# A change to a kernel

A Trainium2 kernel in Tile for eight cores. Each change is traced through the code before it is run; then its result is given, and at the end why.

## The inputs

From the reference program:

~~~python
kernel_name = 'mk_decoder_postln_d1_seqx_r4_1c490b'
~~~

The reference program's inputs, by name, type and shape, before any split over the cores:

~~~text
x: bfloat16 [16, 256, 512]
fside_S2_0: bfloat16 [256]
ctx_2048: bfloat16 [16, 256, 512]
L0_attn_w_norm: bfloat16 [512]
L0_attn_W_in: bfloat16 [2576, 512]
L0_attn_w_conv: bfloat16 [1024, 1, 4]
L0_attn_dt_bias: bfloat16 [16]
L0_attn_A_log: bfloat16 [16]
L0_attn_W_h2i: bfloat16 [1024, 16]
L0_attn_W_out: bfloat16 [512, 1024]
L0_xattn_k: bfloat16 [32, 512]
L0_ffn_W: bfloat16 [512, 512]
L0_ffn_b: bfloat16 [512]
L0_ffn_lora_A: bfloat16 [8, 16, 512]
L0_ffn_lora_B: bfloat16 [8, 512, 16]
L0_ffn_gate_w: bfloat16 [8, 512]
L0_ffn_gate_b: bfloat16 [8]
~~~

## The kernel

This version passes the check below.

~~~python
import numpy as np
import ml_dtypes
import concourse.tile as tile
import concourse.bass as bass
from concourse import mybir
from concourse.libnrt import TRN2_NUM_CORES_PER_NODE, PhysicalAddress, get_dma_mask_from_physical, logical_to_physical_core_id
BF = mybir.dt.bfloat16
F32 = mybir.dt.float32
U16 = mybir.dt.uint16
ALU = mybir.AluOpType
ACT = mybir.ActivationFunctionType
N_CORES = 8
def _gather_plan(node_id_4):
    phys = [logical_to_physical_core_id(lg, node_id_4, trn_type="TRN2") for lg in range(TRN2_NUM_CORES_PER_NODE)]
    plan = {}
    bits = lambda first, rs: sum(get_dma_mask_from_physical(phys[first + r], phys[first]).bit_count() for r in rs)
    for lg, ps in enumerate(phys):
        first = lg - lg % N_CORES
        pd = phys[first]
        total = (bits(first, range(1, 4)), bits(first, range(4, N_CORES)))
        plan[ps] = (lg % N_CORES, pd, get_dma_mask_from_physical(ps, pd), total)
    return plan
def input_shard_spec():
    ax = ("core_a", "core_b", "hbm")
    return {"x": (ax, None, None), "ctx_2048": (ax, None, None)}
def _const_table():
    I = np.eye(128)
    J = I[::-1]
    bo = np.kron(np.eye(8), np.kron(np.ones((8, 8)), np.eye(2)))
    sel16 = np.zeros((128, 256))
    for h in range(16):
        sel16[h, h * 16:(h + 1) * 16] = 1.0
    selx = np.zeros((128, 8, 16))
    for c in range(8):
        selx[:64, c, 2 * c] = 1.0 / 64
        selx[64:, c, 2 * c + 1] = 1.0 / 64
    selT = np.zeros((128, 2, 128))
    for p in range(128):
        for t in range(2):
            selT[p, t, t * 8 + p // 16::32] = 1.0
    t = np.concatenate([I, selx.reshape(128, -1), selT.reshape(128, -1), J, bo, 2 * I, sel16, np.repeat(I, 2, axis=1)], axis=1)
    return t.astype(ml_dtypes.bfloat16)
def kernel(tc, ins, outs):
    nc = tc.nc
    out = outs[0]
    x_d, ctx_d = ins["x"], ins["ctx_2048"]
    tabn = _const_table()
    ncol = tabn.shape[1]
    tab_d = nc.inline_tensor(tabn, name="ctab")
    iota_d = nc.inline_tensor(np.tile(np.arange(8, dtype=np.float32), (128, 1)), name="iota8")
    kpad_d = nc.dram_tensor("kpad", [32, 640], BF)
    import contextlib
    es = contextlib.ExitStack()
    with es:
        wp = es.enter_context(tc.sbuf_pool(name="w", bufs=1))
        ps = es.enter_context(tc.psum_pool(name="ps", bufs=1))
        BUFS = dict(pj=3, cv=2, acc=2, tr=1)
        TAG = dict(pbc="pj", pxi="pj", pz="pj", pdt="pj", pcv="cv", pyi00="acc", pyi02="cv", pyi10="cv", pyi12="pj", pga="cv", pxt="tr", ptx="acc", pc="acc", pr="acc", pw="acc", pwarm="acc", pxm="cv", pgr="cv", py="tr", pdr="cv", pgk="acc",
                   pY="pj", pt4="acc", pt32="cv", pr1="acc", pr2="cv", po="acc", pf="pj")
        def psum(name, dt=F32, shape=(128, 512)):
            t = TAG.get(name, "tr")
            return ps.tile(list(shape), dt, name=name, tag=t, bufs=BUFS[t])
        krev = wp.tile([32, 640], BF, name="krev")
        nc.gpsimd.memset(krev[:], 0.0)
        grow = wp.tile([1, 138], BF, name="grow")
        nc.gpsimd.memset(grow[:], 0.0)
        warm = wp.tile([128, 512], BF, name="warm")
        nc.vector.memset(warm[:], 0.0)
        nc.scalar.preload_act_table_set("natural_log_exp_and_others")
        skip = wp.tile([128, 4], BF, name="skip")
        x_sb = wp.tile([128, 4, 512], BF, name="x_sb")
        def ldx(p):
            for b in range(2):
                nc.sync.dma_start(out=x_sb[b:128:2, 2 * p:2 * p + 2, :], in_=x_d[b, 128 * p:128 * p + 128, :].rearrange("(q t) d -> t q d", q=2))
        tab = wp.tile([128, ncol], BF, name="tab")
        wn = wp.tile([128, 512], BF, name="wn")
        WiT = wp.tile([128, 4, 2576], BF, name="WiT")
        Wi = ins["L0_attn_W_in"]
        def wi(a, n):
            nc.sync.dma_start_transpose(out=WiT[:, :, a:a + n], in_=Wi[a:a + n, :])
        ldx(0)
        ldx(1)
        nc.sync.dma_start(out=wn[:], in_=bass.AP(tensor=ins["L0_attn_w_norm"], offset=0, ap=[[0, 128], [1, 512]]))
        nc.sync.dma_start(out=tab[:, 0:512], in_=tab_d[:, 0:512])
        wi(2048, 528)
        dtb = wp.tile([16, 1], BF, name="dtb")
        nc.gpsimd.dma_start(out=dtb[:], in_=ins["L0_attn_dt_bias"][:].unsqueeze(1))
        alog = wp.tile([128, 2], BF, name="alog")
        for t in range(2):
            nc.gpsimd.dma_start(out=alog[:, t:t + 1], in_=bass.AP(tensor=ins["L0_attn_A_log"], offset=8 * t, ap=[[1, 8], [0, 16], [1, 1]]))
        wcv = wp.tile([128, 8, 4], BF, name="wcv")
        nc.gpsimd.dma_start(out=wcv[:], in_=ins["L0_attn_w_conv"].rearrange("(c p) o k -> p c (o k)", p=128))
        for q in range(4):
            nc.gpsimd.dma_start(out=skip[:, q:q + 1], in_=bass.AP(tensor=ins["fside_S2_0"], offset=64 * q, ap=[[1, 64], [0, 2], [1, 1]]))
        wi(1024, 256)
        wi(1280, 256)
        nc.sync.dma_start(out=tab[:, 512:ncol], in_=tab_d[:, 512:ncol])
        wi(1536, 256)
        wi(1792, 256)
        kraw = wp.tile([32, 512], BF, name="kraw")
        nc.sync.dma_start(out=kraw[:], in_=ins["L0_xattn_k"][:, :])
        wi(0, 512)
        wi(512, 512)
        wh = wp.tile([128, 8, 32], BF, name="wh")
        nc.gpsimd.memset(wh[:, :, 16:32], 0.0)
        nc.sync.dma_start(out=wh[:, :, 0:16], in_=ins["L0_attn_W_h2i"].rearrange("(c p) h -> p c h", p=128))
        ctxi = nc.dram_tensor("ctxi", [512, 512], BF)
        nc.sync.dma_start(out=ctxi.rearrange("(t b) d -> t b d", b=2), in_=ctx_d.rearrange("b t d -> t b d"))
        ctx = wp.tile([128, 4, 512], BF, name="ctx")
        WoT = wp.tile([128, 8, 512], BF, name="WoT")
        nc.sync.dma_start_transpose(out=WoT[:], in_=ins["L0_attn_W_out"][:, :])
        ctxT = wp.tile([128, 4, 512], BF, name="ctxT")
        ctxR = wp.tile([128, 4, 512], BF, name="ctxR")
        ctr = nc.dram_tensor("ctr", [128, 2048], BF)
        ctrev = nc.dram_tensor("ctrev", [128, 2048], BF)
        nc.sync.dma_start_transpose(out=ctxT[:], in_=ctxi[:, :])
        nc.sync.dma_start(out=ctx[:], in_=ctxi.rearrange("(q p) d -> p q d", q=4))
        WfT = wp.tile([128, 4, 512], BF, name="WfT")
        GA = wp.tile([128, 4, 144], BF, name="GA")
        I = tab[:, 0:128]
        SELX = tab[:, 128:256].rearrange("p (c m) -> p c m", c=8)
        SELT = tab[:, 256:512].rearrange("p (c m) -> p c m", c=2)
        J = tab[:, 512:640]
        BO = tab[:, 640:768]
        I2 = tab[:, 768:896]
        SEL16 = tab[0:16, 896:1152]
        IP = tab[:, 1152:1408].rearrange("p (a b) -> p a b", b=2)
        nc.gpsimd.tensor_copy(out=krev[:, 0:512], in_=kraw[:, ::-1])
        nc.sync.dma_start(out=kpad_d[:, :], in_=krev[:])
        tp = es.enter_context(tc.sbuf_pool(name="tp", bufs=3))
        Tg = []
        for g in range(4):
            Tt = tp.tile([128, 8, 512], BF, name="T", tag="T")
            Tg.append(Tt)
            nc.sync.dma_start(out=Tt[:],
                              in_=bass.AP(tensor=kpad_d, offset=g * 8 * 640, ap=[[1, 128], [640, 8], [1, 512]]))
            if g == 0:
                nc.sync.dma_start(out=ctr[:, :], in_=ctxT[:].rearrange("p k t -> p (k t)"))
                nc.sync.dma_start(out=ctrev.rearrange("p (k t) -> k p t", k=4), in_=ctr[::-1, :].rearrange("p (k t) -> k p t", k=4))
            if g == 1:
                nc.sync.dma_start(out=ctxR[:].rearrange("p k t -> p (k t)"), in_=ctrev[:, :])
                nc.sync.dma_start_transpose(out=WfT[:], in_=ins["L0_ffn_W"][:, :])
                nc.sync.dma_start_transpose(out=GA[:, :, 0:128], in_=ins["L0_ffn_lora_A"].rearrange("e r d -> (e r) d"))
                gw = wp.tile([8, 512], BF, name="gw")
                nc.sync.dma_start(out=gw[:], in_=ins["L0_ffn_gate_w"][:, :])
                brow = wp.tile([128, 512], BF, name="brow")
                nc.sync.dma_start(out=brow[:], in_=bass.AP(tensor=ins["L0_ffn_b"], offset=0, ap=[[0, 128], [1, 512]]))
                nc.sync.dma_start(out=grow[:, 128:136], in_=ins["L0_ffn_gate_b"][:].unsqueeze(0))
                lBn = wp.tile([128, 4, 8, 16], BF, name="lBn")
                for t in range(4):
                    nc.sync.dma_start(out=lBn[:, t], in_=ins["L0_ffn_lora_B"][:, t * 128:(t + 1) * 128, :].rearrange("e p r -> p e r"))
                iota = wp.tile([128, 8], F32, name="iota")
                nc.sync.dma_start(out=iota[:], in_=iota_d[:, :])
        ones = wp.tile([1, 128], BF, name="ones")
        nc.vector.memset(ones[:], 1.0)
        pwarm = psum("pwarm")
        for i in range(18):
            nc.tensor.matmul(pwarm[:], warm[:, 0:128], warm[:], start=True, stop=True)
        sp = es.enter_context(tc.sbuf_pool(name="s", bufs=2))
        xnT = wp.tile([128, 4, 2, 2, 128], BF, name="xnT")
        epsr = wp.tile([128, 1], F32, name="epsr")
        nc.vector.memset(epsr[:], 1.1920929e-07)
        def after(a, b):
            tc.add_manual_dep(a.ins, b.ins.name, mybir.DependencyInfo(mybir.DependencyClass.NoSync, mybir.DependencyReason.DATA), reason="order")
        last = {}
        def rms(p):
            ss = sp.tile([128, 2], F32, name="ss")
            pt = psum("ptx", BF, (128, 4, 2, 128))
            xws = []
            for l in range(2):
                junk = sp.tile([128, 512], BF, name="junk", tag="mine0", bufs=1)
                nc.scalar.activation(out=junk[:], in_=x_sb[:, 2 * p + l], func=ACT.Square, accum_out=ss[:, l:l + 1])
                xw = sp.tile([128, 512], BF, name="xw", tag="xx", bufs=4)
                nc.vector.tensor_tensor(out=xw[:], in0=x_sb[:, 2 * p + l], in1=wn[:], op=ALU.mult)
                xws.append(xw)
            lns = sp.tile([128, 2], F32, name="lns")
            nc.scalar.activation(out=lns[:], in_=ss[:], func=ACT.Ln, scale=1.0 / 512, bias=epsr[:])
            rst = sp.tile([128, 2], F32, name="rst")
            last["rms"] = nc.scalar.activation(out=rst[:], in_=lns[:], func=ACT.Exp, scale=-0.5)
            for l in range(2):
                xn = sp.tile([128, 512], BF, name="xn", tag="xx", bufs=4)
                nc.vector.tensor_scalar(out=xn[:], in0=xws[l][:], scalar1=rst[:, l:l + 1], scalar2=None, op0=ALU.mult)
                for kt in range(4):
                    nc.tensor.transpose(pt[:, kt, l], xn[:, kt * 128:(kt + 1) * 128], I)
            nc.vector.tensor_copy(out=xnT[:, :, p], in_=pt[:])
        wcv32 = wp.tile([128, 32], F32, name="wcv32")
        with tc.high_priority():
            rms(0)
        for i in range(4):
            nc.tensor.matmul(pwarm[:], warm[:, 0:128], warm[:], start=True, stop=True)
        rms(1)
        dtb32 = wp.tile([16, 1], F32, name="dtb32")
        nA = wp.tile([128, 2], F32, name="nA")
        dt16 = wp.tile([16, 512], BF, name="dt16")
        dA = wp.tile([128, 2, 2, 128, 2], F32, name="dA")
        def dt_all():
            nc.gpsimd.tensor_copy(out=dtb32[:], in_=dtb[:])
            after(nc.scalar.activation(out=nA[:], in_=alog[:], func=ACT.Exp), last["rms"])
            nc.gpsimd.tensor_scalar(out=nA[:], in0=nA[:], scalar1=-1.0, scalar2=None, op0=ALU.mult)
            pdt = psum("pdt", F32, (128, 512))
            for kt in range(4):
                nc.tensor.matmul(pdt[0:16, :], WiT[:, kt, 2048:2064], xnT[:, kt].rearrange("p a b t -> p (a b t)"), start=(kt == 0), stop=(kt == 3))
            dab = wp.tile([16, 512], F32, name="dab")
            nc.scalar.activation(out=dab[:], in_=pdt[0:16, :], func=ACT.Abs, bias=dtb32[:])
            nc.scalar.activation(out=dab[:], in_=dab[:], func=ACT.Exp, scale=-1.0)
            nc.scalar.activation(out=dab[:], in_=dab[:], func=ACT.Ln, bias=1.0)
            drl = wp.tile([16, 512], F32, name="drl")
            nc.vector.tensor_scalar(out=drl[:], in0=pdt[0:16, :], scalar1=dtb32[:], scalar2=0.0, op0=ALU.add, op1=ALU.max)
            nc.vector.tensor_tensor(out=dt16[:], in0=drl[:], in1=dab[:], op=ALU.add)
            for t in range(2):
                pd = psum("pdr")
                nc.tensor.matmul(pd[:], SEL16[:, t * 128:(t + 1) * 128], dt16[:], start=True, stop=True)
                last["dA"] = nc.scalar.activation(out=dA[:, t].rearrange("p a t b -> p (a t b)"), in_=pd[:], func=ACT.Exp, scale=nA[:, t:t + 1])
        dg = wp.tile([128, 128, 16], BF, name="dg")
        whT = wp.tile([128, 2, 128], BF, name="whT")
        def conv_setup():
            nc.gpsimd.tensor_copy(out=wcv32[:], in_=wcv[:].rearrange("p c k -> p (c k)"))
            wcp = wcv[:, 0:4].rearrange("p c k -> p (c k)").rearrange("p (a b) -> p a b", b=2)
            for h in range(2):
                qs = slice(64 * h, 64 * h + 64)
                nc.vector.tensor_tensor(out=dg[:, qs].rearrange("p m (a b) -> p m a b", b=2), in0=IP[:, qs].unsqueeze(2).broadcast_to([128, 64, 8, 2]),
                                        in1=wcp.unsqueeze(1).broadcast_to([128, 64, 8, 2]), op=ALU.mult)
            pw = psum("pw", BF, (128, 2, 128))
            for c in range(8):
                g = 32 * (c // 2)
                nc.tensor.transpose(pw[g:g + 32, c % 2], wh[:, c], I)
            nc.scalar.copy(out=whT[:], in_=pw[:])
        skip32 = wp.tile([128, 4], F32, name="skip32")
        nc.gpsimd.tensor_copy(out=skip32[:], in_=skip[:])
        BOs = wp.tile([128, 4, 128], BF, name="BOs")
        for q in range(4):
            nc.gpsimd.tensor_scalar(out=BOs[:, q], in0=BO, scalar1=skip32[:, q:q + 1], scalar2=None, op0=ALU.mult)
        lB = wp.tile([128, 512], BF, name="lB")
        lBs = wp.tile([128, 2], BF, name="lBs")
        def hilo(out, in_, shape):
            cp = sp.tile([128, 4, 256], F32, name="cp", bufs=1)
            sm = cp[0:shape[0], 0:shape[1]]
            w = 256
            nc.gpsimd.tensor_tensor(out=sm, in0=in_[:, :, 0:w], in1=in_[:, :, w:2 * w], op=ALU.add)
            while w > 1:
                w //= 2
                nc.gpsimd.tensor_tensor(out=sm[:, :, 0:w], in0=sm[:, :, 0:w], in1=sm[:, :, w:2 * w], op=ALU.add)
            hi, lo = out[:, :, 0:1], out[:, :, 1:2]
            nc.gpsimd.tensor_copy(out=hi, in_=sm[:, :, 0:1])
            nc.gpsimd.tensor_tensor(out=lo, in0=sm[:, :, 0:1], in1=hi, op=ALU.subtract)
        def bias_sum():
            bj = wp.tile([1, 512], BF, name="bj", tag="wn")
            bs = wp.tile([1, 1], F32, name="bs")
            after(nc.scalar.activation(out=bj[:], in_=brow[0:1, :], func=ACT.Copy, accum_out=bs[:]), last["table"])
            nc.gpsimd.tensor_copy(out=grow[:, 136:137], in_=bs[:])
            nc.gpsimd.tensor_tensor(out=grow[:, 137:138], in0=bs[:], in1=grow[:, 136:137], op=ALU.subtract)
        def ffn_setup():
            wd = bass.AP(tensor=WfT[:].tensor, offset=WfT[:].offset, ap=[WfT[:].ap[0], [640, 4], [1, 128]])
            nc.gpsimd.tensor_tensor(out=wd, in0=wd, in1=I.unsqueeze(1).broadcast_to([128, 4, 128]), op=ALU.add)
            hilo(GA[:, :, 136:138], WfT[:], (128, 4))
            pl = psum("pl", BF, (128, 544))
            for kt in range(4):
                nc.tensor.transpose(pl[:, 512 + 8 * kt:520 + 8 * kt], gw[:, kt * 128:(kt + 1) * 128], tab[0:8, 0:8])
            for t in range(4):
                nc.tensor.transpose(pl[:, t * 128:(t + 1) * 128], lBn[:, t].rearrange("p e r -> p (e r)"), I)
            nc.vector.tensor_copy(out=lB[:], in_=pl[:, 0:512])
            hilo(lBs[:].unsqueeze(1), lB[:].unsqueeze(1), (128, 1))
            nc.vector.tensor_copy(out=GA[:, :, 128:136], in_=pl[:, 512:544].rearrange("p (k e) -> p k e", e=8))
        xiS = wp.tile([128, 8, 518], BF, name="xiS")
        nc.gpsimd.memset(xiS[:, :, 0:6], 0.0)
        hst = [wp.tile([128, 2, 128, 2], F32, name=f"hst{p}") for p in range(2)]
        kvp = es.enter_context(tc.sbuf_pool(name="kvp", bufs=1))
        st = es.enter_context(tc.sbuf_pool(name="st", bufs=4))
        eps5 = wp.tile([128, 1], F32, name="eps5")
        nc.vector.memset(eps5[:], 1e-5)
        def ln_bn(pb):
            s6 = st.tile([128, 6], F32, name="s6")
            nc.vector.bn_stats(out=s6[:], in_=pb[:])
            return s6
        def ln_mv(s6):
            mv = st.tile([128, 2], F32, name="mv")
            nc.vector.bn_aggr(out=mv[:], in_=s6[:])
            return mv
        def ln_ng(mv):
            ng = st.tile([128, 1], F32, name="ng")
            nc.vector.tensor_scalar(out=ng[:], in0=mv[:, 0:1], scalar1=-1.0, scalar2=None, op0=ALU.mult)
            return ng
        def ln_nm(ng, rs2):
            nm = st.tile([128, 1], F32, name="nm")
            nc.scalar.activation(out=nm[:], in_=ng[:], func=ACT.Copy, scale=rs2[:])
            return nm
        def ln_stats(pb, act=False):
            mv = ln_mv(ln_bn(pb))
            return mv, ln_ng(mv) if act else None
        def ln_rs(mv):
            rs = st.tile([128, 1], F32, name="rs")
            rs2 = st.tile([128, 1], F32, name="rs2")
            after(nc.scalar.activation(out=rs[:], in_=mv[:, 1:2], func=ACT.Ln, bias=eps5[:]), last["table"])
            nc.scalar.activation(out=rs2[:], in_=rs[:], func=ACT.Exp, scale=-0.5)
            return rs2
        def act_sum(pb, func):
            s = st.tile([128, 1], F32, name="as" + func.name)
            junk = wp.tile([128, 512], BF, name="junk2", tag="wn")
            nc.scalar.activation(out=junk[:], in_=pb[:], func=func, accum_out=s[:])
            return s
        def act_rs(s, ss):
            return list(act_rs_steps(s, ss))[-1]
        def act_rs_steps(s, ss):
            m2 = st.tile([128, 1], F32, name="am2")
            nc.scalar.activation(out=m2[:], in_=s[:], func=ACT.Square, scale=1.0 / 512)
            mn = st.tile([128, 1], F32, name="amn")
            nc.scalar.activation(out=mn[:], in_=s[:], func=ACT.Copy, scale=-1.0 / 512)
            be = st.tile([128, 1], F32, name="abe")
            nc.scalar.activation(out=be[:], in_=m2[:], func=ACT.Identity, scale=-1.0, bias=eps5[:])
            rs = st.tile([128, 1], F32, name="rs")
            rs2 = st.tile([128, 1], F32, name="rs2")
            yield
            nc.scalar.activation(out=rs[:], in_=ss[:], func=ACT.Ln, scale=1.0 / 512, bias=be[:])
            yield
            nc.scalar.activation(out=rs2[:], in_=rs[:], func=ACT.Exp, scale=-0.5)
            yield
            nm = st.tile([128, 1], F32, name="nm")
            nc.scalar.activation(out=nm[:], in_=mn[:], func=ACT.Copy, scale=rs2[:])
            yield rs2, nm
        def ln_out(pb, st2, rs2, dst, split):
            mv, ng = st2
            if split:
                nc.vector.tensor_scalar(out=dst[:, 0:split], in0=pb[:, 0:split], scalar1=mv[:, 0:1], scalar2=rs2[:], op0=ALU.subtract, op1=ALU.mult)
            if split < 512:
                nm = ln_nm(ng, rs2)
                nc.scalar.activation(out=dst[:, split:], in_=pb[:, split:], func=ACT.Identity, scale=rs2[:], bias=nm[:])
        def mamba_a(p):
            xn = xnT[:, :, p].rearrange("p k l t -> p k (l t)")
            BC = []
            for which in range(2):
                pb = psum("pbc", F32, (128, 2, 256))
                for t in range(2):
                    c0 = 2064 + which * 256 + t * 128
                    for kt in range(4):
                        nc.tensor.matmul(pb[:, t], WiT[:, kt, c0:c0 + 128], xn[:, kt], start=(kt == 0), stop=(kt == 3))
                sb = sp.tile([128, 2, 256], BF, name=f"bc{which}")
                (nc.scalar.copy if p == 0 else nc.vector.tensor_copy)(out=sb[:], in_=pb[:])
                BC.append(sb)
            if p == 0:
                dt_all()
                conv_setup()
            pxm = psum("pxm")
            xsl = []
            o0 = 256 * p
            for c2 in range(4):
                pb = psum("pxi", F32, (128, 2, 256))
                for j in range(2):
                    c0 = 1024 + (c2 + 4 * j) * 128
                    for kt in range(4):
                        nc.tensor.matmul(pb[:, j], WiT[:, kt, c0:c0 + 128], xn[:, kt], start=(kt == 0), stop=(kt == 3))
                nc.scalar.copy(out=xiS[:, c2::4, 6 + o0:262 + o0], in_=pb[:])
                xs = sp.tile([128, 2, 256], BF, name="xs", bufs=4)
                xsl.append(xs)
                npe = 1
                pv = psum("pcv", F32, (128, 2, 256))
                for j in range(npe):
                    for k in range(4):
                        nc.tensor.matmul(pv[:, j], dg[:, :, (c2 + 4 * j) * 4 + k], xiS[:, c2 + 4 * j, o0 + 2 * k:o0 + 2 * k + 256], start=(k == 0), stop=(k == 3))
                silus = [nc.scalar.activation(out=xs[:, 0:npe], in_=pv[:, 0:npe], func=ACT.Silu)]
                c = c2 + 4
                win = [xiS[:, c, o0 + 2 * k:o0 + 2 * k + 256] for k in range(4)]
                tap = [wcv32[:, c * 4 + k:c * 4 + k + 1] for k in range(4)]
                ca = wp.tile([128, 256], F32, name="cap", tag="drl") if c2 == 0 else sp.tile([128, 256], F32, name="ca", bufs=3)
                if c2 == 0:
                    cp = sp.tile([128, 4, 256], F32, name="cp", bufs=1)
                    for k in range(4):
                        nc.gpsimd.tensor_scalar(out=cp[:, k], in0=win[k], scalar1=tap[k], scalar2=None, op0=ALU.mult)
                    nc.gpsimd.tensor_tensor(out=cp[:, 0:2], in0=cp[:, 0:2], in1=cp[:, 2:4], op=ALU.add)
                    nc.gpsimd.tensor_tensor(out=ca[:], in0=cp[:, 0], in1=cp[:, 1], op=ALU.add)
                    late = (xs, ca)
                else:
                    nc.vector.tensor_scalar(out=ca[:], in0=win[0], scalar1=tap[0], scalar2=None, op0=ALU.mult)
                    for k in range(1, 4):
                        nc.vector.scalar_tensor_tensor(out=ca[:], in0=win[k], scalar=tap[k], in1=ca[:], op0=ALU.mult, op1=ALU.add)
                    silus.append(nc.scalar.activation(out=xs[:, 1], in_=ca[:], func=ACT.Silu))
                if c2 == 2:
                    silus.append(nc.scalar.activation(out=late[0][:, 1], in_=late[1][:], func=ACT.Silu))
                    after(silus[-1], silus[-2])
                if p == 0:
                    for a in silus:
                        after(a, last["dA"])
            for c in range(8):
                nc.tensor.matmul(pxm[0:16, 0:256], SELX[:, c], xsl[c % 4][:, c // 4], start=(c == 0), stop=(c == 7))
            g16 = sp.tile([16, 256], BF, name="g16")
            nc.vector.tensor_tensor(out=g16[:], in0=pxm[0:16, 0:256], in1=dt16[:, 256 * p:256 * p + 256], op=ALU.mult)
            pgr = psum("pgr", F32, (128, 2, 256))
            for t in range(2):
                nc.tensor.matmul(pgr[:, t], SEL16[:, t * 128:(t + 1) * 128], g16[:], start=True, stop=True)
            u = sp.tile([128, 2, 256], F32, name="u", bufs=1)
            nc.vector.tensor_tensor(out=u[:], in0=pgr[:], in1=BC[0][:], op=ALU.mult)
            for t in range(2):
                for b in range(2):
                    init = 0.0 if p == 0 else hst[0][:, t, 127, b:b + 1]
                    nc.vector.tensor_tensor_scan(out=hst[p][:, t, :, b], data0=dA[:, t, p, :, b], data1=u[:, t].rearrange("p (t b) -> p t b", b=2)[:, :, b],
                                                 initial=init, op0=ALU.mult, op1=ALU.add)
            hc = sp.tile([128, 2, 256], BF, name="hc")
            nc.vector.tensor_tensor(out=hc[:], in0=hst[p][:].rearrange("p a t b -> p a (t b)"), in1=BC[1][:], op=ALU.mult)
            py = psum("py")
            for t in range(2):
                nc.tensor.matmul(py[:, 0:256], SELT[:, t], hc[:, t], start=(t == 0), stop=(t == 1))
            y16 = sp.tile([128, 256], BF, name="y16")
            nc.scalar.copy(out=y16[:], in_=py[:, 0:256])
            return y16
        def mamba_z(p, y16):
            xn = xnT[:, :, p].rearrange("p k l t -> p k (l t)")
            zs = sp.tile([128, 8, 256], BF, name="zs")
            yz = zs
            for c2 in range(4):
                pb = psum("pz", F32, (128, 2, 256))
                for j in range(2):
                    c0 = (c2 * 2 + j) * 128
                    for kt in range(4):
                        nc.tensor.matmul(pb[:, j], WiT[:, kt, c0:c0 + 128], xn[:, kt], start=(kt == 0), stop=(kt == 3))
                a = nc.scalar.activation(out=zs[:, 2 * c2:2 * c2 + 2], in_=pb[:], func=ACT.Silu)
                last.setdefault("silu", []).append(a)
                if p == 0:
                    after(a, last["dA"])
            if p == 1:
                last["table"] = nc.scalar.preload_act_table_set("natural_log_exp_and_others")
                for a in last["silu"]:
                    after(last["table"], a)
            for c4 in range(0, 4, 2):
                pyis = [psum(f"pyi{p}{c4}", F32, (128, 2, 256)) for _ in range(2)]
                for j in range(2):
                    for k in range(2):
                        g = 32 * (c4 + k)
                        nc.tensor.matmul(pyis[k][:, j], whT[g:g + 32, j], y16[g:g + 32], start=True, stop=True, tile_position=(g, 0))
                for k in range(2):
                    cs = slice(2 * (c4 + k), 2 * (c4 + k) + 2)
                    nc.vector.tensor_tensor(out=yz[:, cs], in0=pyis[k][:], in1=zs[:, cs], op=ALU.mult)
            return yz
        def mamba_out(p, yz):
            vs = []
            for l in range(2):
                pr = psum("pr1" if p == 0 else "pr2")
                nc.tensor.matmul(pr[:], I2, x_sb[:, 2 * p + l], start=True, stop=False)
                for c in range(8):
                    nc.tensor.matmul(pr[:], yz[:, c, l * 128:(l + 1) * 128], WoT[:, c], start=False, stop=(c == 7))
                v = sp.tile([128, 512], BF, name=f"v{l}")
                with tc.high_priority() if p == 0 else contextlib.nullcontext():
                    st2 = ln_stats(pr, l != p)
                    ln_out(pr, st2, ln_rs(st2[0]), v, 512 if l == p else 0)
                vs.append(v)
            return vs
        def prep(q, v):
            p, l = q // 2, q % 2
            pt = psum("pvt", BF, (128, 4, 128))
            for kt in range(4):
                nc.tensor.transpose(pt[:, kt], v[:, kt * 128:(kt + 1) * 128], I)
            vT = sp.tile([128, 4, 64, 2], BF, name="vT")
            nc.scalar.copy(out=vT[:].rearrange("p k t b -> p (k t b)"), in_=pt[:].rearrange("p k t -> p (k t)"))
            return vT
        def mkkv(q, vT, kv):
            p, l = q // 2, q % 2
            n = 2 if q == 0 else 1
            w = 8 // n
            for hh in range(n):
                for mb in range(4):
                    hs = slice(w * hh, w * hh + w)
                    i0 = vT[:, mb].rearrange("p (h i) b -> p h i b", i=8)[:, hs].unsqueeze(3).broadcast_to([128, w, 8, 8, 2])
                    i1 = ctxT[:, mb, 128 * q:128 * q + 128].rearrange("p (h j b) -> p h j b", j=8, b=2)[:, hs].unsqueeze(2).broadcast_to([128, w, 8, 8, 2])
                    nc.vector.tensor_tensor(out=kv[:, mb, hs].rearrange("p h (i j b) -> p h i j b", i=8, j=8), in0=i0, in1=i1, op=ALU.mult)
            return kv
        def skip_term(q, v):
            w = sp.tile([128, 512], BF, name="wsk", tag="xx", bufs=4)
            nc.gpsimd.tensor_tensor(out=w[:], in0=v[:], in1=ctx[:, q], op=ALU.mult)
            pg = psum("pgk")
            nc.tensor.matmul(pg[:], BOs[:, q], w[:], start=True, stop=True)
            s = sp.tile([128, 512], BF, name="sk", bufs=4)
            nc.scalar.copy(out=s[:], in_=pg[:])
            nc.gpsimd.tensor_tensor(out=s[:], in0=s[:], in1=ctx[:, q], op=ALU.mult)
            last["pool"] = nc.gpsimd.tensor_tensor(out=s[:], in0=s[:], in1=v[:], op=ALU.add)
            return s
        def conv_mm(q, kv, hg, mid={}):
            Y = sp.tile([128, 4, 4, 128], BF, name="Y")
            for h4 in range(4):
                h = hg * 4 + h4
                py = psum("pY", F32, (128, 4, 128))
                for d in range(4):
                    nc.tensor.matmul(py[:, d:4], Tg[q][:, h, 384 - 128 * d:512 - 128 * d], kv[:, 0:4 - d, h], start=(d == 0), stop=(d == 3))
                nc.scalar.copy(out=Y[:, :, h4], in_=py[:])
                for f in mid.get(h4, ()):
                    f()
            return Y
        def conv_p(q, hg, Y, P, lbs=range(4)):
            p, l = q // 2, q % 2
            for lb in lbs:
                t0 = 128 * q + 64 * hg
                in1 = ctxR[:, lb, t0:t0 + 64].rearrange("p (h i b) -> p h i b", i=8, b=2).unsqueeze(3).broadcast_to([128, 4, 8, 8, 2])
                nc.vector.tensor_tensor(
                    out=P[:, lb, :, 64 * hg:64 * hg + 64].rearrange("p i (h j b) -> p h i j b", h=4, b=2),
                    in0=Y[:, lb].rearrange("p h (i j b) -> p h i j b", i=8, j=8), in1=in1, op=ALU.mult)
        terms = {0: 4, 1: 4, 2: 4, 3: 4}
        def presum(q, P):
            n = 8
            while n > terms[q]:
                n //= 2
                for lb in range(4):
                    e = nc.gpsimd if q < 2 else nc.vector
                    last[f"ps{q}"] = e.tensor_tensor(out=P[:, lb, 0:n], in0=P[:, lb, 0:n], in1=P[:, lb, n:2 * n], op=ALU.add)
        def presum_half(P, hg, lbs=range(4)):
            cs = slice(64 * hg, 64 * hg + 64)
            for lb in lbs:
                nc.vector.tensor_tensor(out=P[:, lb, 0:4, cs], in0=P[:, lb, 0:4, cs], in1=P[:, lb, 4:8, cs], op=ALU.add)
        def isum(q, sv, P, mid={}):
            po = psum("po")
            for lb in range(4):
                for f in mid.get(lb, ()):
                    f()
                for i in range(terms[q]):
                    nc.tensor.matmul(po[:, lb * 128:(lb + 1) * 128], P[:, lb, i], J, start=(lb == 0 and i == 0), stop=False)
            nc.tensor.matmul(po[:], I, sv[:], start=False, stop=True)
            return po
        def ln3(po, st2, rs2, split):
            o = sp.tile([128, 512], BF, name="x3", tag="xx", bufs=4)
            ln_out(po, st2, rs2, o, split)
            return o
        def ffn_tm(q, x3, name=None):
            pt = psum(name or ("pt3" if q < 3 else "pt4"), BF, (128, 4, 128))
            for kt in range(4):
                nc.tensor.transpose(pt[:, kt], x3[:, kt * 128:(kt + 1) * 128], I)
            return pt, [sp.tile([128, 2, 128], BF, name=f"x3T{h}") for h in range(2)]
        def ffn_tc(pt, x3T, h, copy):
            copy(out=x3T[h][:], in_=pt[:, 2 * h:2 * h + 2])
        def ffn_t(q, x3, copy=nc.scalar.copy):
            pt, x3T = ffn_tm(q, x3)
            for h in range(2):
                ffn_tc(pt, x3T, h, copy)
            return x3T
        def ffn_g(x3T):
            pga = psum("pga")
            nc.tensor.matmul(pga[:, 0:138], ones[:], grow[:], start=True, stop=False)
            for kt in range(4):
                nc.tensor.matmul(pga[:, 0:138], x3T[kt // 2][:, kt % 2], GA[:, kt, 0:138], start=False, stop=(kt == 3))
            return pga
        def ffn_b():
            pf = psum("pf")
            nc.tensor.matmul(pf[:], ones[:], brow[0:1, :], start=True, stop=False)
            return pf
        def ffn_w(x3T, pf, kts=range(4)):
            for kt in kts:
                nc.tensor.matmul(pf[:], x3T[kt // 2][:, kt % 2], WfT[:, kt], start=False, stop=False)
            return pf
        def hold(pf, n):
            for _ in range(n):
                nc.tensor.matmul(pf[:], warm[:, 0:128], warm[:], start=False, stop=False)
        plans = [_gather_plan(0), _gather_plan(1)]
        n_arms = TRN2_NUM_CORES_PER_NODE * (1 if plans[0] == plans[1] else 4)
        def slot(q, rank):
            return outg[q][0][:, rank - 1] if rank < 4 else outg[q][1][:, rank - 4]
        def send(q, mine, cc):
            for arm in tc.SwitchCoreId([mybir.EngineType.Pool], n=n_arms):
                rank, pd, mask, total = plans[arm.node_id_4 & 1][arm.pa.phys]
                to = PhysicalAddress.from_phys(pd)
                if rank == 0:
                    if q == 0:
                        cc.wait_entry_barrier(synchronizes=[])
                    for f in range(2):
                        cc.wait_inc(cc.sems[2 * q + f], total[f], acquire=[outg[q][f]])
                else:
                    cc.remote_dma_fused([bass.RemoteDMATransfer(
                        dma_engine_mask=mask, srcs=[mine[:]], dsts=[bass.Dst(slot(q, rank), rid=to.rid, pnc=to.pnc, write_sem=cc.sems[2 * q + rank // 4].sem)],
                        alu_op=bass.HOSTGEN_ALU_COPY)])
        def gate_a(pga, gaps=(), act=None, first=None):
            lg = pga[:, 128:136]
            mx = st.tile([128, 8], F32, name="mx")
            nc.vector.max(out=mx[:], in_=lg)
            th = st.tile([128, 1], F32, name="th")
            nc.scalar.activation(out=th[:], in_=mx[:, 0:1], func=ACT.Exp, scale=-1.0, bias=mx[:, 1:2])
            ix = st.tile([128, 8], U16, name="ix")
            if first:
                first()
            nc.vector.max_index(out=ix[:], in_max=mx[:], in_values=lg)
            for g in gaps[:1]:
                g()
            ixf = st.tile([128, 2], F32, name="ixf")
            nc.vector.tensor_copy(out=ixf[:], in_=ix[:, 0:2])
            for g in gaps[1:]:
                g()
            ln1 = st.tile([128, 1], F32, name="ln1")
            if act:
                next(act)
            nc.scalar.activation(out=ln1[:], in_=th[:], func=ACT.Ln, bias=1.0)
            rc = st.tile([128, 1], F32, name="rc")
            if act:
                next(act)
            nc.scalar.activation(out=rc[:], in_=ln1[:], func=ACT.Exp, scale=-1.0)
            return pga, th, ixf, rc
        def gate_mask2(pga, th, ixf, rc):
            gb = st.tile([128, 8], F32, name="gb")
            nc.vector.tensor_scalar(out=gb[:], in0=iota[:], scalar1=ixf[:, 1:2], scalar2=th[:], op0=ALU.is_equal, op1=ALU.mult)
            return gb
        def gate_mask(gb, pga, th, ixf, rc):
            gs = st.tile([128, 8], F32, name="gs")
            nc.vector.scalar_tensor_tensor(out=gs[:], in0=iota[:], scalar=ixf[:, 0:1], in1=gb[:], op0=ALU.is_equal, op1=ALU.add)
            return gs
        def gate_apply(gs, pga, th, ixf, rc):
            xa = sp.tile([128, 8, 16], BF, name="xa")
            nc.vector.scalar_tensor_tensor(out=xa[:], in0=pga[:, 0:128].rearrange("p (e r) -> p e r", e=8), scalar=rc[:],
                                           in1=gs[:].unsqueeze(2).broadcast_to([128, 8, 16]), op0=ALU.mult, op1=ALU.mult)
            return xa
        def gate_b(*a):
            return gate_apply(gate_mask(gate_mask2(*a), *a), *a)
        def ffn_xt(xa):
            pxt = psum("pxt", BF, (128, 128))
            nc.tensor.transpose(pxt[:], xa[:].rearrange("p e r -> p (e r)"), I)
            xaT = sp.tile([128, 128], BF, name="xaT")
            nc.scalar.copy(out=xaT[:], in_=pxt[:])
            return xaT
        def ffn_xm(xaT, pga):
            nc.tensor.matmul(pga[:, 138:140], xaT[:], lBs[:], start=True, stop=True)
        def mean_act(pga):
            sm = st.tile([128, 4], F32, name="sm")
            mn = st.tile([128, 1], F32, name="amn")
            nc.scalar.activation(out=sm[:], in_=pga[:, 136:140], func=ACT.Copy, scale=-1.0 / 512, accum_out=mn[:])
            m2 = st.tile([128, 1], F32, name="am2")
            nc.scalar.activation(out=m2[:], in_=mn[:], func=ACT.Square)
            be = st.tile([128, 1], F32, name="abe")
            nc.scalar.activation(out=be[:], in_=m2[:], func=ACT.Identity, scale=-1.0, bias=eps5[:])
            return mn, be
        def mean_sum(pga):
            sm = st.tile([128, 1], F32, name="sm1")
            nc.vector.tensor_reduce(out=sm[:], in_=pga[:, 136:140], axis=mybir.AxisListType.X, op=ALU.add)
            return sm
        def mean_be(sm):
            m2 = st.tile([128, 1], F32, name="am2")
            nc.vector.tensor_tensor(out=m2[:], in0=sm[:], in1=sm[:], op=ALU.mult)
            be = st.tile([128, 1], F32, name="abe")
            nc.vector.tensor_scalar(out=be[:], in0=m2[:], scalar1=-1.0 / 512 ** 2, scalar2=1e-5, op0=ALU.mult, op1=ALU.add)
            return be
        def mean(sm):
            mn = st.tile([128, 1], F32, name="amn")
            nc.vector.tensor_scalar(out=mn[:], in0=sm[:], scalar1=1.0 / 512, scalar2=None, op0=ALU.mult)
            return mn
        def sq_rs(ss, be):
            return list(sq_rs_steps(ss, be))[-1]
        def ln_rs_steps(mv):
            rs = st.tile([128, 1], F32, name="rs")
            rs2 = st.tile([128, 1], F32, name="rs2")
            nc.scalar.activation(out=rs[:], in_=mv[:, 1:2], func=ACT.Ln, bias=eps5[:])
            yield rs2
            nc.scalar.activation(out=rs2[:], in_=rs[:], func=ACT.Exp, scale=-0.5)
            yield rs2
        def sq_rs_steps(ss, be):
            rs = st.tile([128, 1], F32, name="rs")
            rs2 = st.tile([128, 1], F32, name="rs2")
            nc.scalar.activation(out=rs[:], in_=ss[:], func=ACT.Ln, scale=1.0 / 512, bias=be[:])
            yield rs2
            nc.scalar.activation(out=rs2[:], in_=rs[:], func=ACT.Exp, scale=-0.5)
            yield rs2
        def ffn_xl(xaT, pf):
            nc.tensor.matmul(pf[:], xaT[:], lB[:], start=False, stop=True)
        def finish(q, pf, st2, rs2, cc, split):
            mine = sp.tile([128, 512], BF, name="mine", tag=f"mine{q % 2}", bufs=1)
            if st2 is None:
                nc.scalar.activation(out=mine[:], in_=pf[:], func=ACT.Identity, scale=rs2[0][:], bias=rs2[1][:])
            else:
                ln_out(pf, st2, rs2, mine, split)
            with tc.high_priority():
                send(q, mine, cc)
            engines = [mybir.EngineType.SP] + [mybir.EngineType.Activation] * (q == 3)
            for arm in tc.SwitchCoreId(engines, n=n_arms):
                if arm.logical % N_CORES == 0:
                    o = out.rearrange("(r b) (q t) d -> q t b r d", b=2, t=64)[q]
                    second = nc.scalar if q == 3 else nc.sync
                    second.dma_start(out=o[:, :, 0], in_=mine[:])
                    for f, rs in ((0, slice(1, 4)), (1, slice(4, 8))):
                        for b in range(2):
                            (second if b else nc.sync).dma_start(out=o[:, b, rs], in_=outg[q][f][b:128:2])
        def newP():
            return kvp.tile([128, 4, 8, 128], BF, name="P", bufs=2)
        def newkv():
            return kvp.tile([128, 4, 8, 128], BF, name="kv", bufs=2)
        ya = mamba_a(0)
        yb = mamba_a(1)
        z0 = mamba_z(0, ya)
        z1 = mamba_z(1, yb)
        bias_sum()
        v0 = mamba_out(0, z0)
        vT0 = prep(0, v0[0])
        vT1 = prep(1, v0[1])
        kv0 = mkkv(0, vT0, newkv())
        v1 = mamba_out(1, z1)
        kv1 = mkkv(1, vT1, newkv())
        sv0 = skip_term(0, v0[0])
        sv1 = skip_term(1, v0[1])
        big = wp.tile([128, 4, 2576], BF, name="big", tag="WiT")
        bigf = big[:].rearrange("p a b -> p (a b)")
        P3t = wp.tile([128, 8, 518], BF, name="P3t", tag="xiS")
        def Pview(f):
            return f.rearrange("p (m i c) -> p m i c", m=4, i=8)
        P2 = Pview(bigf[:, 4096:8192])
        P3 = Pview(P3t[:].rearrange("p a b -> p (a b)")[:, 0:4096])
        with tc.manual_schedule(engines={mybir.EngineType.PE, mybir.EngineType.Activation, mybir.EngineType.DVE}):
            P0, P1 = newP(), newP()
            Y00 = conv_mm(0, kv0, 0)
            Y01 = conv_mm(0, kv0, 1)
            conv_p(0, 0, Y00, P0)
            conv_p(0, 1, Y01, P0)
            vT2 = prep(2, v1[0])
            kv2 = mkkv(2, vT2, newkv())
            sv2 = skip_term(2, v1[0])
            presum(0, P0)
            Y10 = conv_mm(1, kv1, 0)
            vT3 = prep(3, v1[1])
            Y11 = conv_mm(1, kv1, 1)
            conv_p(1, 0, Y10, P1)
            conv_p(1, 1, Y11, P1)
            sv3 = skip_term(3, v1[1])
            presum(1, P1)
            kv3 = mkkv(3, vT3, bigf[:, 0:4096].rearrange("p (m h c) -> p m h c", m=4, h=8))
            tc.hold_ready_signals([list(range(8))], last["ps1"].ins)
            ffn_setup()
            Y20 = conv_mm(2, kv2, 0)
            Y21 = conv_mm(2, kv2, 1)
            conv_p(2, 0, Y20, P2)
            po0 = isum(0, sv0, P0)
            conv_p(2, 1, Y21, P2, range(0, 2))
            l0 = ln_stats(po0)
            rl0 = ln_rs(l0[0])
            conv_p(2, 1, Y21, P2, range(2, 4))
            x30 = ln3(po0, l0, rl0, 512)
            Y30 = conv_mm(3, kv3, 0)
            presum(2, P2)
            t0 = ffn_t(0, x30)
            po1 = isum(1, sv1, P1)
            l1 = ln_stats(po1)
            rl1 = ln_rs(l1[0])
            pga0 = ffn_g(t0)
            pf0 = ffn_w(t0, ffn_b())
            a0 = gate_a(pga0)
            x31 = ln3(po1, l1, rl1, 512)
            conv_p(3, 0, Y30, P3)
            presum_half(P3, 0)
            X = {}
            Y31 = conv_mm(3, kv3, 1, {2: [lambda: X.update(t1=ffn_t(1, x31))]})
            t1 = X["t1"]
            g0 = gate_b(*a0)
            outg = []
            for q in range(3):
                og = [tp.tile([128, 4, 512], BF, name="og", tag="T") if q == 0 else kvp.tile([128, 4, 512], BF, name="og", tag="kv" if q == 1 else "P", bufs=2) for _ in range(2)]
                outg.append((og[0][:, 0:3], og[1][:]))
            outg.append((bigf[:, 8192:9728].rearrange("p (r d) -> p r d", r=3), dg[:].rearrange("p a b -> p (a b)").rearrange("p (r d) -> p r d", r=4)))
            with tc.collective(replica_groups=[list(range(8))], shared_outs=[o for og in outg for o in og], sems=8) as cc:
                def keep(name, steps):
                    for v in steps:
                        X[name] = v
                        yield
                def mul(lb):
                    return lambda: conv_p(3, 1, Y31, P3, [lb])
                pre = [lambda lb=lb: presum_half(P3, 1, [lb]) for lb in range(4)]
                xts = []
                po2 = isum(2, sv2, P2, {2: [lambda: xts.append(ffn_xt(g0))]})
                xt0 = xts[0]
                ffn_xm(xt0, pga0)
                ffn_xl(xt0, pf0)
                mul(0)()
                mul(1)()
                pga1 = ffn_g(t1)
                mn0, be0 = mean_act(pga0)
                rs0 = keep("rs0", sq_rs_steps(act_sum(pf0, ACT.Square), be0))
                s6 = ln_bn(po2)
                pre[0]()
                l2 = ln_mv(s6)
                pre[1]()
                ng2 = ln_ng(l2)
                rl2 = ln_rs_steps(l2)
                next(rl2)
                next(rs0)
                rl2 = next(rl2)
                pf1 = ffn_w(t1, ffn_b())
                def nm_gap():
                    yield X.update(r=next(rs0))
                    yield X.update(nl2=ln_nm(ng2, rl2), nm0=ln_nm(mn0, X["rs0"]))
                a1 = gate_a(pga1, [mul(3), pre[2]], nm_gap(), mul(2))
                x32 = sp.tile([128, 512], BF, name="x3", tag="xx", bufs=4)
                nc.scalar.activation(out=x32[:], in_=po2[:], func=ACT.Identity, scale=rl2[:], bias=X["nl2"][:])
                finish(0, pf0, None, (X["rs0"], X["nm0"]), cc, 0)
                gb1 = gate_mask2(*a1)
                pre[3]()
                gs1 = gate_mask(gb1, *a1)
                g1 = gate_apply(gs1, *a1)
                po3 = isum(3, sv3, P3)
                xt1 = ffn_xt(g1)
                pt, t2 = ffn_tm(2, x32, "pt32")
                ffn_tc(pt, t2, 0, nc.scalar.copy)
                ffn_tc(pt, t2, 1, nc.scalar.copy)
                l3 = ln_mv(ln_bn(po3))
                rl3 = ln_rs(l3)
                pf2 = ffn_b()
                ffn_xm(xt1, pga1)
                ffn_xl(xt1, pf1)
                pga2 = ffn_g(t2)
                x33 = ln3(po3, (l3, None), rl3, 512)
                ss1 = act_sum(pf1, ACT.Square)
                mn1, be1 = mean_act(pga1)
                pf2 = ffn_w(t2, pf2, range(0, 2))
                pt, t3 = ffn_tm(3, x33)
                rs1 = keep("rs1", sq_rs_steps(ss1, be1))
                a2 = gate_a(pga2, [lambda: ffn_tc(pt, t3, 0, nc.vector.tensor_copy), lambda: ffn_tc(pt, t3, 1, nc.vector.tensor_copy)], rs1)
                pf2 = ffn_w(t2, pf2, range(2, 4))
                pga3 = ffn_g(t3)
                rs1 = X["rs1"]
                nm1 = ln_nm(mn1, rs1)
                g2 = gate_b(*a2)
                finish(1, pf1, None, (rs1, nm1), cc, 0)
                xt2 = ffn_xt(g2)
                pf3 = ffn_b()
                ffn_xm(xt2, pga2)
                ffn_xl(xt2, pf2)
                a3 = gate_a(pga3)
                ss2 = act_sum(pf2, ACT.Square)
                ffn_w(t3, pf3)
                gb3 = gate_mask2(*a3)
                sm2 = mean_sum(pga2)
                gs3 = gate_mask(gb3, *a3)
                be2 = mean_be(sm2)
                g3 = gate_apply(gs3, *a3)
                mn2 = mean(sm2)
                rs2 = sq_rs(ss2, be2)
                xt3 = ffn_xt(g3)
                ffn_xm(xt3, pga3)
                ffn_xl(xt3, pf3)
                finish(2, pf2, (mn2, None), rs2, cc, 512)
                ss3 = act_sum(pf3, ACT.Square)
                sm3 = mean_sum(pga3)
                be3 = mean_be(sm3)
                mn3 = mean(sm3)
                finish(3, pf3, (mn3, None), sq_rs(ss3, be3), cc, 512)
~~~

## The check

Each version is built for the chip and then run in the instruction-level simulator with its race detector on. The run must end, and the outputs must be finite and agree with the reference within bounds. A version can fail by a data race, a semaphore race, a deadlock, NaN or inf, wrong values, a read of memory that it has not written, or a refusal by the build. The simulator fills memory that was never written with NaN and refuses most reads of bytes that still belong to an earlier tile. Tile gives a tile its slot at its first write; tiles of one tag take their slots in the order in which the code first writes them, while other ready work may be reordered; a deadlock over slots is found when the kernel is built. The race detector takes semaphore waits and drains, with what follows from them, as order. Queue order serves between TensorE's matmuls and transposes, except in the row-tile case below; on another engine it does not order a compute instruction's write after an earlier compute instruction's read, whatever the distance. It also counts as data races, when nothing orders them, two engines on one PSUM bank and 32-partition quadrant, reads included; two matmuls from different row tiles of one tiling mode into one bank and quadrant; and two Pool instructions in which different Q7 cores both read or both write the same 16 partitions, the cores being counted from each operand's start partition. A wait on an engine's compute instruction covers its earlier compute instructions. Most reads of SBUF or PSUM bytes last written under another tensor's name are refused, padding included.

## Change 1, to the kernel above

~~~diff
--- before.py
+++ after.py
@@ -628,9 +628,9 @@
             be = st.tile([128, 1], F32, name="abe")
             nc.vector.tensor_scalar(out=be[:], in0=m2[:], scalar1=-1.0 / 512 ** 2, scalar2=1e-5, op0=ALU.mult, op1=ALU.add)
             return be
-        def mean(sm):
+        def mean(sm, sign=1):
             mn = st.tile([128, 1], F32, name="amn")
-            nc.vector.tensor_scalar(out=mn[:], in0=sm[:], scalar1=1.0 / 512, scalar2=None, op0=ALU.mult)
+            nc.vector.tensor_scalar(out=mn[:], in0=sm[:], scalar1=sign / 512, scalar2=None, op0=ALU.mult)
             return mn
         def sq_rs(ss, be):
             return list(sq_rs_steps(ss, be))[-1]
@@ -791,19 +791,25 @@
                 ffn_xm(xt1, pga1)
                 ffn_xl(xt1, pf1)
                 pga2 = ffn_g(t2)
+                sm1 = mean_sum(pga1)
+                be1 = mean_be(sm1)
+                mn1 = mean(sm1, -1)
                 x33 = ln3(po3, (l3, None), rl3, 512)
                 ss1 = act_sum(pf1, ACT.Square)
-                mn1, be1 = mean_act(pga1)
                 pf2 = ffn_w(t2, pf2, range(0, 2))
                 pt, t3 = ffn_tm(3, x33)
-                rs1 = keep("rs1", sq_rs_steps(ss1, be1))
-                a2 = gate_a(pga2, [lambda: ffn_tc(pt, t3, 0, nc.vector.tensor_copy), lambda: ffn_tc(pt, t3, 1, nc.vector.tensor_copy)], rs1)
+                rs1 = sq_rs(ss1, be1)
+                def fin1():
+                    yield X.update(nm1=ln_nm(mn1, rs1))
+                    yield finish(1, pf1, None, (rs1, X["nm1"]), cc, 0)
+                a2 = gate_a(pga2, [], fin1())
+                gb2 = gate_mask2(*a2)
+                ffn_tc(pt, t3, 0, nc.vector.tensor_copy)
+                ffn_tc(pt, t3, 1, nc.vector.tensor_copy)
                 pf2 = ffn_w(t2, pf2, range(2, 4))
                 pga3 = ffn_g(t3)
-                rs1 = X["rs1"]
-                nm1 = ln_nm(mn1, rs1)
-                g2 = gate_b(*a2)
-                finish(1, pf1, None, (rs1, nm1), cc, 0)
+                gs2 = gate_mask(gb2, *a2)
+                g2 = gate_apply(gs2, *a2)
                 xt2 = ffn_xt(g2)
                 pf3 = ffn_b()
                 ffn_xm(xt2, pga2)
~~~

### Trace

1. The diff, hunk by hunk.
 - `mean(sm, sign=1)`: the scalar becomes `sign / 512`. It writes one `[128,1]` F32 tile of tag `amn` in `st`.
 - After `pga2 = ffn_g(t2)`: `sm1 = mean_sum(pga1)`, `be1 = mean_be(sm1)` and `mn1 = mean(sm1, -1)`. Four VectorE instructions read PSUM columns 136:140 of `pga1` (tag `cv`) and write tags `sm1`, `am2`, `abe`, `amn`.
 - `mean_act(pga1)` goes. With it go three ScalarE instructions and one use of tag `sm`.
 - `keep("rs1", ...)` becomes `sq_rs(ss1, be1)`, so Ln and Exp are issued at once.
 - `fin1()` is a generator given to `gate_a(pga2, [], fin1())`. It issues `ln_nm` and then `finish(1, ...)`, touching `mine1`, `pf1`, the Pool send and the SP output DMAs.
 - `gb2` is split out. The two `ffn_tc` copies of `pt` into `t3` move from between `max_index` and `ln1` to after `gate_mask2`. `gate_b` becomes `gate_mask` plus `gate_apply`.

2. Arithmetic of the mean. `mean_act` gave `mn1` as the sum of the four columns times -1/512, and `be1` as eps minus the mean squared. The new code gives `sm1` times `-1/512` through `sign / 512`, and `mean_be` gives `m2 * (-1/512**2) + 1e-5`. In `finish`, with `st2 is None`, the result is `Identity(scale=rs2[0], bias=rs2[1])`, that is pf*rs + nm, with nm = `mn1` scaled by `rs1`. This is (pf - mean)*rs. The sign is right for this path. The other callers, `mean(sm2)` and `mean(sm3)`, keep sign 1, and they go through `ln_out`, which subtracts.

3. Are columns 136:140 of `pga1` written before `sm1`? `ffn_g(t1)` writes 0:138 through `pga[:, 0:138]`. `ffn_xm(xt1, pga1)` writes 138:140 and is traced before `sm1`. Its `start=True` clears bits over the whole bank but not data, as the Trainium skill states for PSUM, so columns 136 and 137 keep their sums. All four columns are written under the name `pga1`. The same `mean_sum` form already serves `pga2` and `pga3`: one PSUM input, F32 output in SBUF, which VectorE may do.

4. Bank conflict on `pga1`? After `ffn_xm` no TensorE write reaches that bank until it is given to a later tile. Earlier VectorE reads of it (`max`, `max_index`, `gate_apply`) are on the same engine as the new read. ScalarE read it only in `mean_act`, now gone, so one cross-engine pairing disappears. Tile puts the wait from `ffn_xm` to `sm1`.

5. Slots of tag `cv`, two banks. The order of first writes is pga0 (A), pga1 (B), pt32 (A after pga0), pga2, pga3. While `pga1` still has its later reader `sm1`, `pga2` needs A, freed by the two ScalarE copies of `pt32` into `t2`. `ffn_g(t2)` needs those copies anyway. `pga3` needs B, whose last reader is `sm1`. On VectorE `sm1` precedes `x33`, and `pga3` needs `t3`, which follows `x33`. The slot is therefore released before it is wanted.

6. Could the new engine orders form a cycle? The manual schedule fixes PE, ScalarE and VectorE to code order.
 - PE: `ffn_xm`, `ffn_xl(pf1)`, `ffn_g(t2)`, half of `ffn_w(t2)`, transposes of `x33`, the other half, `ffn_g(t3)`, `ffn_xt(g2)`.
 - ScalarE: `rl3`, Square over `pf1`, Ln, Exp (`rs1`), `th`, `nm1`, `ln1`, `mine`, `rc`.
 - VectorE: bn of `po3`, `sm1`, m2, be1, mn1, `x33`, `max`, `max_index`, `ixf`, `gb2`, two `t3` copies, `gs2`, `xa`.
 `sm1` needs PE's `ffn_xm`, which needs `xt1`, itself copied on ScalarE before `rl3`. `x33` needs `rl3`, which needs only the bn results ahead of `sm1`. Ln needs `be1`, ready before `x33`. `gb2` needs `th`, which needs `max` and ScalarE's earlier work on `pf1`. The `t3` copies then feed `ffn_g(t3)`; `gs2` and `xa` feed `ffn_xt(g2)`, later on PE. Every edge points forward.

7. The generator in Python. `gate_a` calls `next(act)` twice. The first runs to the first `yield`, so `ln_nm` is issued and `X["nm1"]` set. The second evaluates `finish(...)` with `X["nm1"]` present and yields. No third call is made, so no StopIteration arises. `rs1` is assigned by `sq_rs` before the generator starts, and `list(...)[-1]` is `rs2` of the second step. With `gaps=[]`, both slices are empty. The `high_priority` block and the SwitchCoreId loops open and close inside the single `finish` call.

8. Does `finish(1)` between `ln1` and `rc` disturb anything? Its arms name Pool and, for q=1, only SP, since Activation is added for `q == 3`. ScalarE's stream thus has no branch there. `mine1` has one slot and q=1 is its first user; q=3 comes later and waits for its release. Pool sends still come in the order 0, 1, 2, 3, with sems 2 and 3 and totals unchanged. `outg[1]` is untouched by the diff.

9. Small slots, `st` with 4 buffers. `sm1`: three uses. `amn`, `abe`, `am2`: four each. `gb`: four. For `rs` and `rs2`, rs1 comes after rl3, rs0 and rl2; the slot it may wait for belongs to rl1 or earlier, consumed by `x31` long before. `pf3` in tag `pj` takes a slot freed by `pf0`'s `mine`, and `pf1` is now freed earlier than before. No new tag is introduced, so space does not grow.

10. The moved `t3` copies: `pt` (tag `acc`) is held a little longer, until after `gb2`. No later tile takes `acc` after it. The `x3T0`/`x3T1` slots come from `t1`, whose last reader is `ffn_w(t1)`, earlier on PE. `gate_mask(gb2, *a2)` and `gate_apply(gs2, *a2)` receive the argument lists they declare.

11. Weighing: no fault was found. The riskiest new access is VectorE's read of `pga1[:, 136:140]`, closed by `ffn_xm(xt1, pga1)` being traced before it and by `pga3` needing `t3`, which follows it. The moved `finish(1)` keeps its send order and its inputs. The forecast is that the check passes.

Verdict before the run: it passes the check (chance of passing: 91 in 100).

### Result

The version passed the check.

## Why change 1 passed

A near version read memory that it had not written, or went out of bounds:

~~~text
concourse.bass_interp.WorkerFailure: Worker process crashed during simulation: 1 (exit code 1), 2 (exit code 1), 3 (exit code 1), 4 (exit code 1), 5 (exit code 1), 6 (exit code 1), 7 (exit code 1), 8 (exit code 1)
Worker 1 raised RuntimeError: Attempt to read data for sbuf tensor x3T0_2433 (id: 228) accessed memory that's potentially conflicting with
- x3T0_1284 (line 522, id: 176)
(The other workers' errors are in this exception's `raised`, and on stderr.)
~~~

From that version to this one:

~~~diff
--- before.py
+++ after.py
@@ -804,9 +804,9 @@
                     yield finish(1, pf1, None, (rs1, X["nm1"]), cc, 0)
                 a2 = gate_a(pga2, [], fin1())
-                pf2 = ffn_w(t2, pf2, range(2, 4))
-                pga3 = ffn_g(t3)
                 gb2 = gate_mask2(*a2)
                 ffn_tc(pt, t3, 0, nc.vector.tensor_copy)
                 ffn_tc(pt, t3, 1, nc.vector.tensor_copy)
+                pf2 = ffn_w(t2, pf2, range(2, 4))
+                pga3 = ffn_g(t3)
                 gs2 = gate_mask(gb2, *a2)
                 g2 = gate_apply(gs2, *a2)
~~~

The fragile place is the pair of copies that fill `t3`. The kernel before the change passed them to `gate_a` as gaps, so they were issued before `gate_a` returned, ahead of `pga3 = ffn_g(t3)`. Change 1 empties that list (`gate_a(pga2, [], fin1())`), so their position among the following lines matters. `ffn_tm` only creates the `x3T` tiles; the first writes are the `ffn_tc(pt, t3, ...)` lines. Here they precede `ffn_g(t3)`, so each matmul reads bytes already written under that tile's name, and Tile derives the wait from VectorE to TensorE.

The near version has `pga3 = ffn_g(t3)` before both copies. The read is then traced with no earlier writer: there is nothing to wait for, and the tile's slot still carries its former owner. The message says this: a read of `x3T0_2433` met bytes of `x3T0_1284`. The tile read is `t3`'s, since only its copies change places with a read between the two versions; with two buffers in `sp`, the former owner is likely `t1`'s tile. The rule that a tile gets its slot at its first write, and that stale bytes are refused, comes from the stated check. The only difference is that `ffn_w(t2, ...)` and `ffn_g(t3)` moved below the copies; the `ffn_w` half reads `t2`, already written, so it is harmless in either place.

On a chip. No chip run of this version is shown, and a pass in the simulator leaves that open.

The trace in hindsight. The forecast was right. Step 6 decided it: it lists the two `t3` copies and says they "then feed `ffn_g(t3)`". It did not name the write-before-read order as the place to fear; step 10 treated the moved copies as a matter of slots, and step 11 gave the riskiest access to `pga1`. Step 1 is false in "Four VectorE instructions read PSUM columns 136:140": four are issued, but only the `tensor_reduce` in `mean_sum` reads PSUM; the other three read SBUF results. The pass settles for the simulator the slot and cycle doubts of steps 5, 6 and 9. Step 9's origin of the `pf3` slot was a guess.

To carry over. When copies leave a callback list and become plain lines, check that they stand before the first instruction that reads their tile, because a read traced ahead of the tile's first write gets no wait and finds another tile's bytes, as here, or memory never written.
